# A change to a kernel

A Trainium2 kernel in raw Bass. Each change is traced through the code before it is run; then its result is given, and at the end why.

## The inputs

From the reference program:

~~~python
kernel_name = 'mk_perceiver_d1_seqx_r2_6fbb17'
~~~

The reference program's inputs, by name, type and shape:

~~~text
x: float32 [4, 128, 512]
ctx_1024: float32 [4, 2048, 512]
L0_xattn_w_proj: float32 [512, 512]
L0_xattn_b_proj: float32 [512]
L0_attn_norm_w: float32 [512]
L0_attn_W_in: float32 [512, 192]
L0_attn_b_in: float32 [192]
L0_attn_W_x: float32 [64, 64]
L0_attn_b_x: float32 [64]
L0_attn_W_dt: float32 [64, 64]
L0_attn_b_dt: float32 [64]
L0_attn_W_out: float32 [64, 512]
L0_attn_b_out: float32 [512]
L0_ffn_gate_w: float32 [8, 512]
L0_ffn_gate_bias: float32 [8]
L0_ffn_w1: float32 [8, 512, 512]
L0_ffn_w3: float32 [8, 512, 512]
L0_ffn_w2: float32 [8, 512, 512]
L0_ffn_sw1: float32 [1024, 512]
L0_ffn_sw3: float32 [1024, 512]
L0_ffn_sw2: float32 [512, 1024]
~~~

## The kernel

This version passes the check below. Parts that the changes do not touch are left out, as marked.

~~~python
import concourse.bass as bass
from concourse import mybir
import numpy as np
F32 = mybir.dt.float32
I32 = mybir.dt.int32
F16 = mybir.dt.float16
U32 = mybir.dt.uint32
ALU = mybir.AluOpType
ACT = mybir.ActivationFunctionType
AX = mybir.AxisListType
P = 128
B = 4
D = 512
C = D // P
S = 2048
J = S // P
HD = 32
HG = P // HD
G = B * C
T = B * P
ST = 64
E = 8
K_TOP = 2
HS = J // 2
MB = HG * HG
KS = 3 * HD
KM = KS + 2
SC = float(HD) ** -0.5
EPS = 1e-5
WS = 16.0
NB = K_TOP * T // P + E - 1
NV = NB - E
STAGES = ([("shared", 0, it) for it in range(C)] + [("shared", 1, 0)] + [("block", k, 0) for k in range(NB)]
          + [("shared", 1, it) for it in range(1, C)])
FRONT = C + 1
STAGE_OF = {(kind, a, it): n for n, (kind, a, it) in enumerate(STAGES)}
def stage_of_block(k):
    return STAGE_OF["block", k, 0]
def seq_of_block(k):
    return 1 if k == 0 else k + 2
def seq_of_stage(n):
    kind, a, _ = STAGES[n]
    return seq_of_block(a) if kind == "block" else 2 * a
def home_of(q):
    return {0: 0, 1: 1, 2: 2}.get(q, (q - 1) % 2)
def splits_at(n):
    kind, k, it = STAGES[n]
    if kind == "shared":
        return {0: [(1, 0), (1, 1)], 1: [(1, 2), (2, 0)], 2: [(2, 2), (2, 1)], 3: [(3, 0)],
                4: [(3, 1), (3, 2)]}.get(n, [])
    return ([(seq_of_block(k + 1), m) for m in (1, 2) if 0 < k < NB - 1]
            + [(seq_of_block(k + 2), 0) for _ in range(1) if k + 2 < NB])
def build_program(nc, t, out):
    sb = nc.alloc_sbuf_tensor
    scoped = []
    def temp(name, shape, dt):
        h = nc.sbuf_tensor(name, shape, dt)
        scoped.append(h)
        return h.__enter__()
    x = sb("x_tok", [P, B, D], F32)
    xn = sb("xn", [P, B, D], F32)
    big = sb("ao_wproj", [P, 2 * B, D], F32)
    ao = big[:, 0:B, :].rearrange("p b (c n) -> p (b c) n", c=C)
    wproj = big[:, B:2 * B, :]
    yg = big
    xr = wproj.bitcast(F16)
    win = sb("win", [P, C, 4 * ST], F32)
    normw = sb("normw", [P, C], F32)
    biases = sb("biases", [P, 2, D], F32)
    bproj, bout, zero = biases[:, 0, :], biases[:, 1, :], biases[:, 0, :]
    wx = sb("wx", [P, 2 * ST], F32)
    wout = sb("wout", [P, D], F32)
    cols = sb("cols", [P, 4], F32)
    eps = sb("eps", [P, 2], F32)
    gwt = sb("gwt", [P, C, E], F32)
    gbias = sb("gbias", [P, B, E], F32)
    iota = sb("iota", [P, E], F32)
    starts = sb("slot_starts", [P, E], F32)
    upper = sb("upper", [P, P], F32)
    one = sb("one", [P, P], F32)
    trih = sb("trih", [P, 2, P], F16)
    idf = sb("idf", [P, P], F32)
    idh = sb("idh", [P, P], F16)
    wst = sb("wst", [P, 2, 3, C, D], F32)
    mv = sb("mv", [P, B, 2], F32)
    st6 = sb("st6", [P, B, 6], F32)
    lnv = sb("lnv", [P, 4, B], F32)
    gwh = sb("gwh", [P, C, 2 * E], F16)
    lgs = sb("lgs", [P, 6, B, E], F32)
    top = sb("top", [P, B, 8], F32)
    topi = sb("topi", [P, B, 8], U32)
    topf = sb("topf", [P, B, 8], F32)
    r1 = sb("r1", [P, 3, B], F32)
    oneh = sb("oneh", [P, K_TOP, B, E], F32)
    selh = sb("selh", [P, B, E], F16)
    rk = sb("rk", [P, 4, B, E], F32)
    ex = sb("ex", [P, 6, E], F32)
    exb = sb("exb", [P, NV, E], F32)
    exo = sb("exo", [P, NV], F32)
    exi = sb("exi", [P, NV], I32)
    posf = sb("posf", [P, K_TOP, B], F32)
    posu = sb("posu", [P, K_TOP, B], U32)
    gk = sb("gk", [P, K_TOP, B], F32)
    kt = temp("kt", [P, 2, HG, S // 4], F32)
    kh = temp("kh", [P, 2, HG, S // 4], F16)
    kl = temp("kl", [P, 2, HG, S // 4], F16)
    kstk = temp("kstk", [KM, 2, HG, S], F16)
    v = temp("v", [P, 2, J, P], F32)
    pt = temp("pt", [P, 4, 2, HG, P], F32)
    ps2 = temp("ps2", [P, 4, HG, P], F32)
    xs = temp("xs", [P, 2, HG, KM], F16)
    q1 = temp("q1", [KS, 2, HG, P], F16)
    q2 = temp("q2", [KM, 2, HG, P], F16)
    mx = temp("mx", [P, HG, HG], F32)
    negm = temp("negm", [P, HG, 2], F32)
    rden = temp("rden", [P, P], F32)
    ones = temp("ones", [P, HD], F32)
    for h in reversed(scoped):
        h.__exit__(None, None, None)
    scoped.clear()
    ws = temp("ws", [P, 3, 2, 3, C, D], F16)
    xh = temp("xh", [P, C, T], F16)
    xl = temp("xl", [P, C, T], F16)
    xt = temp("xt", [P, 2, 2 * C, P], F16)
    hf = temp("hf", [P, 2, T], F32)
    hh = temp("hh", [P, 2, T], F16)
    hl = temp("hl", [P, 2, T], F16)
    x1 = temp("x1", [P, B, D], F32)
    x2 = temp("x2", [P, B, D], F32)
    for h in reversed(scoped):
        h.__exit__(None, None, None)
    scoped.clear()
    temp("first_slot", [P, 2 * 3 * C * D], F16)
    hn = temp("scan_hn", [P, B, D], F32)
    hnT = temp("scan_hnT", [P, C, T], F32)
    uz = temp("scan_uz", [P, T], F32)
    sg = temp("scan_sg", [P, T], F32)
    ut = temp("scan_ut", [P, T], F32)
    dt_ = temp("scan_dt", [P, T], F32)
    aa = temp("scan_a", [P, T], F32)
    bb = temp("scan_b", [P, T], F32)
    hsn = temp("scan_h", [P, T], F32)
    yst = temp("scan_y", [P, T], F16)
    wo = temp("scan_wo", [P, 2, D], F16)
    for h in reversed(scoped):
        h.__exit__(None, None, None)
    scoped.clear()
    xs_rows = nc.dram_tensor("xs_rows", (NB * P, 2 * D), F16, kind="Internal").ap()
    ys_rows = nc.dram_tensor("ys_rows", (NB * P, D), F32, kind="Internal").ap()
    xg, ye = x[:, 0:3, :].bitcast(F16), xn[:, 0:2, :]
    sil = win[:, :, :].rearrange("p (h c) n -> p h (c n)", h=2)
    bank = nc.alloc_psum_tensor("bank", [P, 8, 512], F32)
    def half_bank(n):
        return bank[:, n, :].bitcast(F16)
    sem = nc.alloc_semaphore
    consts = sem("consts_loaded")
# ... lines 157 to 226 left out
    xs_zero = sem("slot_rows_zeroed")
    xs_in = sem("tokens_scattered")
    xr_hi = sem("token_rows_high")
    xr_lo = sem("token_rows_low")
# ... lines 231 to 234 left out
    y_st = [sem("block_out_stored_0"), sem("block_out_stored_1")]
    yg_in = [sem(f"expert_rows_gathered_{b}") for b in range(B)]
    eps_set = sem("eps_set")
    wo_hi = sem("w_out_high")
    wo_lo = sem("w_out_low")
    w_hi = [sem(f"w{m}_hi") for m in range(3)]
    w_lo = [sem(f"w{m}_lo") for m in range(3)]
    a_ready = sem("up_gate_ready")
    b_ready = sem("up_value_ready")
    sil_done = sem("silu_done")
    mul_done = sem("mul_done")
    h_hi = sem("h_hi")
    h_lo = sem("h_lo")
    down_done = sem("down_done")
    y_ready = sem("mixture_ready")
    x3_done = sem("x3_done")
    stored = sem("stored")
    MAXIMA = (range(4, 8), range(8, 13), range(13, MB), range(0, 4))
    def block_of(k):
        h, k = divmod(k, 2 * HG)
        return k // 2, 2 * h + k % 2
    def queries_of(j):
        q = xn[:, :, :].rearrange("p b (c n) -> p (b c) n", c=C)[:, j, :].rearrange("p (a d) -> p a d", a=HG)
        return q, xs[:, j % 2, :, :]
    def maxima_in(i, p):
        j = i + 1 + p // 3
        return [(j, k) for k in MAXIMA[p] if j < G]
    def scores_in(i, p):
        return [n for n in (HS * i + 2 * p + 2, HS * i + 2 * p + 3) if n < HS * G]
    CONSTS = [(wproj[:, :, :], "wproj"), (win[:, :, :], "win"), (normw[:, :], "normw"), (bproj[:, :], "bproj"),
              (bout[:, :], "bout"), (wx[:, :], "wx"), (wout[:, :], "wout"), (cols[:, :], "cols"),
              (gwt[:, :, :], "gwt"), (gbias[:, :, :], "gbias"), (iota[:, :], "iota"), (idf[:, :], "idf")]
    block = nc.Block()
    blk = block.__enter__()
    @blk.sync
    def _(sp):
        def load_k(j):
            if j >= 2:
                sp.wait_ge(split_lo, j - 1)
            sp.dma_start(kt[:, j % 2, :, :], t["keysT"][j]).then_inc(kt_in[j % 2], 16)
        def load_v(j):
            if j >= 2:
                sp.wait_ge(pv_done, HS * (j - 1))
            sp.dma_start(v[:, j % 2, :, :], t["vals"][j]).then_inc(v_in[j % 2], 16)
        def copies(j, h, src, rows):
            for row in rows:
                for q in (2 * h, 2 * h + 1):
                    sp.dma_start(kstk[row:row + HD, j % 2, :, q * S // 4:(q + 1) * S // 4],
                                 src[q * HD:(q + 1) * HD, j % 2, :, :]).then_inc(k_rep[j % 2][h], 16)
        def stack(j, h):
            sp.wait_ge(split_lo, j + 1)
            if j >= 2:
                sp.wait_ge(st_done, HS * (j - 2) + HS // 2 * (h + 1))
            copies(j, h, kh, (0, 2 * HD))
            copies(j, h, kl, (HD,))
        sp.dma_start(x[:, 0, :], t["x"][:, 0, :]).then_inc(x0_in, 16)
        load_k(0)
        sp.dma_start(idh[:, :], t["idh"]).then_inc(id_in, 16)
        sp.dma_start(kstk[KS:KM, :, :, :], t["ones"]).then_inc(id_in, 16)
        sp.dma_start(x[:, 1:B, :], t["x"][:, 1:B, :]).then_inc(x_in, 16)
        load_k(1)
        sp.wait_ge(split_hi, 2)
        copies(0, 0, kh, (0, 2 * HD))
        sp.wait_ge(lo_dve, 1)
        sp.wait_ge(split_lo, 1)
        copies(0, 0, kl, (HD,))
        stack(0, 1)
        stack(1, 0)
        load_k(2)
        load_v(0)
        stack(1, 1)
        load_k(3)
        for i in range(G):
            if i + 4 < G:
                load_k(i + 4)
            if i + 1 < G:
                load_v(i + 1)
            if i + 2 < G:
                stack(i + 2, 0)
                stack(i + 2, 1)
            if i == G - 3:
                for dst, name in CONSTS:
                    sp.dma_start(dst, t[name]).then_inc(consts, 16)
            if i == G - 2:
                for u in range(2):
                    for m in range(3):
                        sp.dma_start(wst[:, u, m, :, :], t["ffw"][2 * u, m]).then_inc(w_in[u][m], 16)
        sp.wait_ge(zero_set, 1)
        for k in range(NB):
            sp.dma_start(xs_rows[k * P:(k + 1) * P, :], zero[:, :].bitcast(F16)).then_inc(xs_zero, 16)
        def load_w(q, m, expert):
            sp.wait_ge(w_lo[m], q - 1)
            sp.dma_start(wst[:, q % 2, m, :, :], t["ffw"][expert, m]).then_inc(w_in[q % 2][m], 16)
        for m in range(3):
            load_w(2, m, 1)
        for m in range(3):
            load_w(3, m, 3)
        for k, m in ((2, 0), (2, 2), (2, 1), (3, 0), (3, 1), (3, 2), (4, 0)):
            load_w(seq_of_block(k), m, 2 + k)
        sp.wait_ge(ove_ready, 1)
        over = [sp.value_load(exi[0:1, j:j + 1], min_val=0, max_val=E - 1) for j in range(NV)]
        def expert_of(k):
            return 2 + k if k < E else over[k - E] + 2
        for k in range(4, NB):
            load_w(seq_of_block(k), 1, expert_of(k))
            load_w(seq_of_block(k), 2, expert_of(k))
            if k + 1 < NB:
                load_w(seq_of_block(k + 1), 0, expert_of(k + 1))
        for b in range(B):
            sp.wait_ge(x3_done, b + 1)
            sp.dma_start(out[b], x1[:, b, :]).then_inc(stored, 16)
        sp.wait_ge(stored, 16 * B)
    NC = 16 * len(CONSTS)
    @blk.scalar
    def _(act):
        def split_keys(j, h):
            heads = slice(h * HG // 2, (h + 1) * HG // 2)
            if h == 0:
                act.wait_ge(kt_in[j % 2], 16 * (j // 2 + 1))
                if j >= 2:
                    for half in range(2):
                        act.wait_ge(k_rep[j % 2][half], 16 * 6 * (j // 2))
            act.activation(kh[:, j % 2, heads, :].rearrange("p a s -> p (a s)"),
                           kt[:, j % 2, heads, :].rearrange("p a s -> p (a s)"), ACT.Copy).then_inc(split_hi, 1)
        def root(ready, count, b0, b1):
            act.wait_ge(ready, count)
            act.activation(lnv[:, 0, b0:b1], mv[:, b0:b1, 1], ACT.Sqrt, bias=eps[:, 0:1]).then_inc(roots, 1)
        def take_queries(j):
            act.wait_ge(qT_ready, j + 1)
            if j >= 2:
                act.wait_ge(m_ready, MB * (j - 1))
            act.activation(q1[:, j % 2, :, :], half_bank(6 + (j + 1) % 2)[0:KS, 512:1024]
                           .rearrange("k (a t) -> k a t", a=HG), ACT.Copy).then_inc(q1_done, 1)
        def take_shifted(j):
            act.wait_ge(sh_ready, j + 1)
            if j >= 2:
                act.wait_ge(st_done, HS * (j - 1))
            act.activation(q2[:, j % 2, :, :], half_bank(6 + j % 2)[0:KM, 512:1024]
                           .rearrange("k (a t) -> k a t", a=HG), ACT.Copy).then_inc(q2_done, 1)
        def queries_high(j):
            q, z = queries_of(j)
            act.wait_ge(xn_done, j // C + 1)
            if j >= 2:
                act.wait_ge(sh_ready, j - 1)
            act.activation(z[:, :, 0:2 * HD].rearrange("p a (r d) -> p a r d", r=2),
                           q.unsqueeze(2).broadcast_to([P, HG, 2, HD]), ACT.Copy).then_inc(xs_hi, 1)
        def exponent(n):
            act.wait_ge(st_done, n + 1)
            if n >= 4:
                act.wait_ge(pv_done, n - 3)
                act.wait_ge(add_done, n - 3)
            act.activation(pt[:, n % 4, :, :, :].rearrange("p j a t -> p (j a t)"),
                           bank[:, 2 * (n % 2):2 * (n % 2) + 2, :].rearrange("p j n -> p (j n)"),
                           ACT.Exp, scale=SC).then_inc(exp_done, 1)
        for h in range(2):
            split_keys(0, h)
        act.wait_ge(eps_set, 2)
        root(ln1_var, 1, 0, 1)
        queries_high(0)
        queries_high(1)
        for h in range(2):
            split_keys(1, h)
        root(ln1_var, B, 1, B)
        take_queries(0)
        take_queries(1)
        for h in range(2):
            split_keys(2, h)
        take_shifted(0)
        exponent(0)
        exponent(1)
        queries_high(2)
        for i in range(G):
            for p in range(HS // 2):
                for n in scores_in(i, p):
                    exponent(n)
                if p == 1 and i + 2 < G:
                    take_queries(i + 2)
                if p < 2 and i + 3 < G:
                    split_keys(i + 3, p)
                if p == 2 and i + 1 < G:
                    take_shifted(i + 1)
                if p == 3 and i + 3 < G:
                    queries_high(i + 3)
        def split_first(m):
            act.wait_ge(w_in[0][m], 16)
            act.activation(ws[:, 0, 0, m, :, :].rearrange("p c n -> p (c n)"),
                           wst[:, 0, m, :, :].rearrange("p c n -> p (c n)"), ACT.Copy, scale=WS).then_inc(w_hi[m], 1)
        def split_high(q, m):
            act.wait_ge(w_in[q % 2][m], 16 * (q // 2 + 1))
            if q >= 3:
                before = C - 1 if q == 3 else stage_of_block(q - 4)
                act.wait_ge((a_ready, b_ready, down_done)[m], before + 1)
            act.activation(ws[:, home_of(q), 0, m, :, :].rearrange("p c n -> p (c n)"),
                           wst[:, q % 2, m, :, :].rearrange("p c n -> p (c n)"), ACT.Copy, scale=WS)\
                .then_inc(w_hi[m], 1)
        def copy_high(b):
            act.wait_ge(h3T_ready, b + 1)
            act.activation(xh[:, :, b * P:(b + 1) * P], bank[:, b, :].rearrange("p (c n) -> p c n", c=C),
                           ACT.Copy).then_inc(xh_done, 1)
        def copy_normed(b):
            act.wait_ge(hnT_ready, b + 1)
            act.activation(hnT[:, :, b * P:(b + 1) * P], bank[:, 4 + b, :].rearrange("p (c n) -> p c n", c=C),
                           ACT.Copy).then_inc(hnT_act, 1)
# ... lines 438 to 446 left out
        act.wait_ge(consts, NC)
        act.activation(wo[:, 0, :], wout[:, :], ACT.Copy, scale=WS).then_inc(wo_hi, 1)
        copy_normed(B - 1)
        split_first(1)
# ... lines 451 to 468 left out
        def silu(n):
            act.wait_ge(a_ready, n + 1)
            if n >= 2:
                act.wait_ge(mul_done, n - 1)
            act.activation(sil[:, n % 2, :], bank[:, 6 if n == 1 else 4, :], ACT.Silu, scale=1.0 / WS)\
                .then_inc(sil_done, 1)
        def hidden_high(n):
            act.wait_ge(mul_done, n + 1)
            if n >= 2:
                act.wait_ge(down_done, n - 1)
            act.activation(hh[:, n % 2, :], hf[:, n % 2, :], ACT.Copy).then_inc(h_hi, 1)
        def copy_out(k):
            act.wait_ge(down_done, stage_of_block(k) + 1)
            if k >= 2:
                act.wait_ge(y_st[k % 2], 16 * (k // 2))
            act.activation(ye[:, k % 2, :], bank[:, 7, :], ACT.Copy, scale=1.0 / WS).then_inc(ye_done, 1)
        for n, (kind, k, it) in enumerate(STAGES):
            todo = splits_at(n)
            silu(n)
            for q, m in todo[:1]:
                split_high(q, m)
            hidden_high(n)
            if n > 0 and STAGES[n - 1][0] == "block":
                copy_out(STAGES[n - 1][1])
            for q, m in todo[1:]:
                split_high(q, m)
    @blk.gpsimd
    def _(pool):
        def split_keys(j, a):
            if a % 2 == 0:
                pool.wait_ge(split_hi, 2 * j + a // 2 + 1)
            low = pool.tensor_tensor(kl[:, j % 2, a, :], kt[:, j % 2, a, :], kh[:, j % 2, a, :], ALU.subtract)
            if a == HG - 1:
                low.then_inc(split_lo, 1)
# ... lines 503 to 507 left out
        def queries_low(j):
            q, z = queries_of(j)
            pool.wait_ge(xs_hi, j + 1)
            pool.tensor_tensor(z[:, :, 2 * HD:KS], q, z[:, :, 0:HD], ALU.subtract).then_inc(xs_lo, 1)
# ... lines 512 to 519 left out
        def pair_sum(n):
            pool.wait_ge(exp_done, n + 1)
            if n >= 4:
                pool.wait_ge(den_done, n - 3)
            pool.tensor_tensor(ps2[:, n % 4, :, :], pt[:, n % 4, 0, :, :], pt[:, n % 4, 1, :, :], ALU.add)\
                .then_inc(add_done, 1)
        def add_bias():
            pool.wait_ge(xn_done, B)
            pool.wait_ge(consts, NC)
            for b in range(B):
                pool.tensor_tensor(x[:, b, :], x[:, b, :], bproj[:, :], ALU.add).then_inc(xb_done, 1)
        for i in range(G):
            for hs in range(HS):
# ... lines 533 to 541 left out
        for b in range(B):
            pool.wait_ge(x1_done, b + 1)
            pool.tensor_tensor(x2[:, b, :], x1[:, b, :], bout[:, :], ALU.add).then_inc(x1b_done, 1)
        for b in range(B):
            pool.wait_ge(h_done, b + 1)
            pool.wait_ge(x1b_done, b + 1)
            pool.tensor_tensor(x2[:, b, :], x2[:, b, :], xn[:, b, :], ALU.add).then_inc(x2p_done, 1)
        for b in range(B):
            pool.wait_ge(xr_hi, b + 1)
            pool.tensor_tensor(xr[:, b, D:2 * D], xn[:, b, :], xr[:, b, 0:D], ALU.subtract).then_inc(xr_lo, 1)
        def load_x(k):
            if k >= 3:
                pool.wait_ge(xt_ready, k - 2)
            pool.dma_start(xg[:, k % 3, :], xs_rows[k * P:(k + 1) * P, :]).then_inc(xg_in[k % 3], 16)
        def store_y(k):
            pool.wait_ge(ye_done, k + 1)
            pool.dma_start(ys_rows[k * P:(k + 1) * P, :], ye[:, k % 2, :]).then_inc(y_st[k % 2], 16)
        pool.wait_ge(pos_ready, 1)
        pool.wait_ge(xs_zero, 16 * NB)
        pool.wait_ge(xr_lo, B)
        for b in range(B):
            for k in range(K_TOP):
                pool.indirect_dma_start(xs_rows, bass.IndirectOffsetOnAxis(posu[:, k, b:b + 1], 0), xr[:, b, :], None)\
                    .then_inc(xs_in, 16)
        pool.wait_ge(xs_in, 16 * K_TOP * B)
        for k in range(3):
            load_x(k)
        for k in range(NB):
            if k + 3 < NB:
                load_x(k + 3)
            if k > 0:
                store_y(k - 1)
        store_y(NB - 1)
        for k in range(2):
            pool.wait_ge(y_st[k], 16 * ((NB + 1 - k) // 2))
        for b in range(B):
            for k in range(K_TOP):
                pool.indirect_dma_start(yg[:, K_TOP * b + k, :], None, ys_rows,
                                        bass.IndirectOffsetOnAxis(posu[:, k, b:b + 1], 0)).then_inc(yg_in[b], 16)
    @blk.vector
    def _(dve):
        links = [0]
        def link(ins):
            links[0] += 1
            ins.then_inc(chain, 1)
            dve.wait_ge(chain, links[0])
        def stats(src, b, done):
            link(dve.bn_stats(st6[:, b, :], src[:, b, :]))
            dve.bn_aggr(mv[:, b, :], st6[:, b, :]).then_inc(done, 1)
        def take_max(j, k):
            a, q = block_of(k)
            dve.wait_ge(m_ready, MB * j + k + 1)
            dve.tensor_reduce(mx[:, a, q:q + 1], bank[:, 4 + k % 2, :], AX.X, ALU.max).then_inc(m_taken, 1)
        def shift(j):
            dve.wait_ge(m_taken, MB * (j + 1))
            z = xs[:, j % 2, :, :]
            dve.tensor_reduce(z[:, :, KS:KS + 1], mx[:, :, :], AX.X, ALU.max, negate=True).then_inc(mx_step, 1)
            dve.tensor_reduce(negm[:, :, 0:1], mx[:, :, :], AX.X, ALU.max, negate=True).then_inc(mx_step, 1)
            dve.wait_ge(mx_step, 4 * j + 1)
            dve.tensor_reduce(negm[:, :, 1:2], z[:, :, KS:KS + 1], AX.X, ALU.max, negate=True).then_inc(mx_step, 1)
            dve.wait_ge(mx_step, 4 * j + 3)
            with nc.allow_low_precision(reason="the sum of two terms is exact and rounded once"):
                dve.tensor_reduce(z[:, :, KS + 1:KM], negm[:, :, :], AX.X, ALU.add).then_inc(mx_step, 1)
        def invert(i):
            dve.wait_ge(den_done, HS * (i + 1))
            if i > 0:
                dve.wait_ge(o_free, i)
            dve.reciprocal(rden[:, :], bank[:, 6 + i % 2, P:2 * P]).then_inc(o_rd, 1)
        def divide(i):
            dve.wait_ge(o_rd, i + 1)
            dve.tensor_tensor(ao[:, i, :], bank[:, 6 + i % 2, 0:P], rden[:, :], ALU.mult).then_inc(o_free, 1)
        def first_norm(b0, b1):
            for b in range(b0, b1):
                stats(x, b, ln1_var)
        def first_normed(b0, b1):
            link(dve.reciprocal(lnv[:, 2, b0:b1], lnv[:, 0, b0:b1]))
            for b in range(b0, b1):
                dve.tensor_scalar(xn[:, b, :], x[:, b, :], mv[:, b, 0:1], lnv[:, 2, b:b + 1], ALU.subtract,
                                  ALU.mult).then_inc(xn_done, 1)
        dve.wait_ge(x0_in, 16)
        first_norm(0, 1)
# ... lines 623 to 637 left out
        def scale_win():
            dve.wait_ge(consts, NC)
            for c in range(C):
                dve.tensor_scalar(win[:, c, :], win[:, c, :], normw[:, c:c + 1], None, ALU.mult)\
                    .then_inc(win_done, 1)
        for i in range(G):
# ... lines 644 to 655 left out
        def split_low(q, m):
            dve.wait_ge(w_hi[m], q + 1)
            dve.scalar_tensor_tensor(ws[:, home_of(q), 1, m, :, :].rearrange("p c n -> p (c n)"),
                                     wst[:, q % 2, m, :, :].rearrange("p c n -> p (c n)"), WS,
                                     ws[:, home_of(q), 0, m, :, :].rearrange("p c n -> p (c n)"),
                                     ALU.mult, ALU.subtract).then_inc(w_lo[m], 1)
        dve.wait_ge(xb_done, B)
        for b in range(B):
            dve.wait_ge(proj_done, b + 1)
            dve.tensor_tensor(x1[:, b, :], bank[:, b, :], x[:, b, :], ALU.add).then_inc(x1_done, 1)
            dve.wait_ge(x1_done, b + 1)
            stats(x1, b, ln2_var)
            dve.wait_ge(roots, 4 + 2 * b)
            link(dve.reciprocal(lnv[:, 2:4, b:b + 1], lnv[:, 0:2, b:b + 1]))
            dve.tensor_scalar(hn[:, b, :], x1[:, b, :], mv[:, b, 0:1], lnv[:, 3, b:b + 1], ALU.subtract, ALU.mult)\
                .then_inc(hn_done, 1)
            dve.tensor_scalar(xn[:, b, :], x1[:, b, :], mv[:, b, 0:1], lnv[:, 2, b:b + 1], ALU.subtract, ALU.mult)\
                .then_inc(h_done, 1)
        dve.wait_ge(one_set, 2)
        dve.tensor_scalar(starts[:, :], iota[:, :], float(P), None, ALU.mult)
        link(dve.tensor_tensor_scan(upper[:, :], one[:, :], idf[:, :], 0.0, ALU.mult, ALU.add))
        dve.tensor_tensor(trih[:, 0, :], upper[:, :], idf[:, :], ALU.subtract).then_inc(tri_done, 1)
        dve.wait_ge(wo_hi, 1)
        dve.scalar_tensor_tensor(wo[:, 1, :], wout[:, :], WS, wo[:, 0, :], ALU.mult, ALU.subtract).then_inc(wo_lo, 1)
        link(dve.tensor_copy(gwh[:, :, 0:E], gwt[:, :, :]))
        dve.tensor_tensor(gwh[:, :, E:2 * E], gwt[:, :, :], gwh[:, :, 0:E], ALU.subtract).then_inc(gw_split, 1)
        split_low(0, 0)
        split_low(0, 1)
        dve.wait_ge(dt_done, 1)
        link(dve.tensor_scalar(aa[:, :], dt_[:, :], -1.0, 1.0, ALU.mult, ALU.add))
        dve.wait_ge(ut_done, 1)
        link(dve.tensor_tensor(bb[:, :], dt_[:, :], ut[:, :], ALU.mult))
        for b in range(B):
            part = slice(b * P, (b + 1) * P)
            scan = dve.tensor_tensor_scan(hsn[:, part], aa[:, part], bb[:, part], 0.0, ALU.mult, ALU.add)
        link(scan)
        dve.wait_ge(sg_done, 1)
        for n in range(2):
            part = slice(n * T // 2, (n + 1) * T // 2)
            dve.tensor_tensor(yst[:, part], hsn[:, part], sg[:, part], ALU.mult)
            link(dve.tensor_tensor(aa[:, part], hsn[:, part], sg[:, part], ALU.mult))
            dve.tensor_tensor(yst[ST:2 * ST, part], aa[ST:2 * ST, part], yst[ST:2 * ST, part], ALU.subtract)\
                .then_inc(y_done, 1)
        def third_norm(b):
            dve.wait_ge(roots, 11 + b)
            link(dve.reciprocal(lnv[:, 2, b:b + 1], lnv[:, 0, b:b + 1]))
            dve.tensor_scalar(xn[:, b, :], x2[:, b, :], mv[:, b, 0:1], lnv[:, 2, b:b + 1], ALU.subtract,
                              ALU.mult).then_inc(h3_done, 1)
        def split_tokens(b):
            dve.wait_ge(xh_done, b + 1)
            dve.tensor_tensor(xl[:, :, b * P:(b + 1) * P], bank[:, b, :].rearrange("p (c n) -> p c n", c=C),
                              xh[:, :, b * P:(b + 1) * P], ALU.subtract).then_inc(xl_done, 1)
        for b in range(B):
            dve.wait_ge(scan_out, b + 1)
            dve.wait_ge(x2p_done, b + 1)
            dve.scalar_tensor_tensor(x2[:, b, :], bank[:, 4 + b, :], 1.0 / WS, x2[:, b, :], ALU.mult, ALU.add)\
                .then_inc(x2_done, 1)
            dve.wait_ge(x2_done, b + 1)
            stats(x2, b, ln3_var)
            if b > 0:
                third_norm(b - 1)
            if b > 1:
                split_tokens(b - 2)
        third_norm(B - 1)
        split_tokens(B - 2)
        split_tokens(B - 1)
        split_low(0, 2)
        dve.wait_ge(log_ready, 1)
        lg = bank[:, 0, 0:B * E].rearrange("p (b e) -> p b e", b=B)
        def over_e(col):
            return r1[:, col, :].unsqueeze(2).broadcast_to([P, B, E])
        link(dve.tensor_reduce(r1[:, 0, :], lg, AX.X, ALU.max))
        dve.tensor_tensor(lgs[:, 0, :, :], lg, over_e(0), ALU.subtract).then_inc(log_sub, 1)
        def choose_experts():
            dve.wait_ge(log_exp, 1)
            link(dve.tensor_reduce(r1[:, 1, :], lgs[:, 1, :, :], AX.X, ALU.add))
            link(dve.reciprocal(r1[:, 2, :], r1[:, 1, :]))
            link(dve.tensor_tensor(lgs[:, 2, :, :], lgs[:, 1, :, :], over_e(2), ALU.mult))
            link(dve.tensor_tensor(lgs[:, 3, :, :], lgs[:, 2, :, :], gbias[:, :, :], ALU.add))
            for b in range(B):
                link(dve.max(top[:, b, :], lgs[:, 3, b, :]))
                link(dve.max_index(topi[:, b, :], top[:, b, :], lgs[:, 3, b, :]))
            link(dve.tensor_copy(topf[:, :, :], topi[:, :, :]))
            for k in range(K_TOP):
                last = dve.tensor_tensor(oneh[:, k, :, :], iota[:, :].unsqueeze(1).broadcast_to([P, B, E]),
                                         topf[:, :, k:k + 1].broadcast_to([P, B, E]), ALU.is_equal)
            link(last)
            dve.tensor_tensor(selh[:, :, :], oneh[:, 0, :, :], oneh[:, 1, :, :], ALU.add).then_inc(sel_done, 1)
        def place_tokens():
            ranks = bank[:, 1, 0:B * E].rearrange("p (b e) -> p b e", b=B)
            total = bank[:, 1, B * E:(B + 1) * E]
            limits, order = starts[:, 1:4], iota[:, 0:NV]
            def per_token(row):
                return row.unsqueeze(1).broadcast_to([P, B, E])
            dve.wait_ge(rank_ready, 1)
            link(dve.tensor_tensor(ex[:, 0:3, :], total.unsqueeze(1).broadcast_to([P, 3, E]),
                                   limits.unsqueeze(2).broadcast_to([P, 3, E]), ALU.is_gt))
            link(dve.tensor_reduce(ex[:, 3, :], ex[:, 0:3, :].rearrange("p j e -> p e j"), AX.X, ALU.add))
            dve.tensor_scalar(rk[:, 1, :, :], ranks, float(P), None, ALU.is_ge)
            link(dve.tensor_tensor_scan(ex[:, 4, :], one[:, 0:E], ex[:, 3, :], 0.0, ALU.mult, ALU.add))
            link(dve.tensor_tensor(ex[:, 5, :], ex[:, 4, :], ex[:, 3, :], ALU.subtract))
            link(dve.tensor_scalar(ex[:, 5, :], ex[:, 5, :], float(P), float((E - 1) * P), ALU.mult, ALU.add))
            link(dve.tensor_tensor(ex[:, 5, :], ex[:, 5, :], starts[:, :], ALU.subtract))
            dve.tensor_tensor(rk[:, 0, :, :], ranks, per_token(starts[:, :]), ALU.add)
            link(dve.tensor_tensor(rk[:, 1, :, :], rk[:, 1, :, :], per_token(ex[:, 5, :]), ALU.mult))
            link(dve.tensor_tensor(rk[:, 0, :, :], rk[:, 0, :, :], rk[:, 1, :, :], ALU.add))
            for k in range(K_TOP):
                last = dve.tensor_tensor(rk[:, 2 + k, :, :], rk[:, 0, :, :], oneh[:, k, :, :], ALU.mult)
            link(last)
            link(dve.tensor_reduce(posf[:, :, :], rk[:, 2:4, :, :], AX.X, ALU.add))
            dve.tensor_copy(posu[:, :, :], posf[:, :, :]).then_inc(pos_ready, 1)
            link(dve.tensor_tensor(exb[:, :, :], ex[:, 4, :].unsqueeze(1).broadcast_to([P, NV, E]),
                                   order.unsqueeze(2).broadcast_to([P, NV, E]), ALU.is_le))
            link(dve.tensor_reduce(exo[:, :], exb[:, :, :], AX.X, ALU.add))
            dve.tensor_scalar(exi[:, :], exo[:, :], float(E - 1), None, ALU.min).then_inc(ove_ready, 1)
            for k in range(K_TOP):
                last = dve.tensor_tensor(rk[:, k, :, :], lgs[:, 2, :, :], oneh[:, k, :, :], ALU.mult)
            link(last)
            link(dve.tensor_reduce(gk[:, :, :], rk[:, 0:2, :, :], AX.X, ALU.add))
        def gated(n):
            dve.wait_ge(sil_done, n + 1)
            dve.wait_ge(b_ready, n + 1)
            dve.scalar_tensor_tensor(hf[:, n % 2, :], bank[:, 7 if n == 1 else 5, :], 1.0 / WS, sil[:, n % 2, :],
                                     ALU.mult, ALU.mult).then_inc(mul_done, 1)
        def hidden_low(n):
            dve.wait_ge(h_hi, n + 1)
            dve.tensor_tensor(hl[:, n % 2, :], hf[:, n % 2, :], hh[:, n % 2, :], ALU.subtract).then_inc(h_lo, 1)
        def slots(k):
            dve.wait_ge(xt_ready, k + 1)
            if k >= 2:
                dve.wait_ge(b_ready, stage_of_block(k - 2) + 1)
            dve.tensor_copy(xt[:, k % 2, :, :], half_bank(6).rearrange("p (c n) -> p c n", c=2 * C)).then_inc(xt_done, 1)
        choose_experts()
        for n, (kind, k, it) in enumerate(STAGES):
            todo = splits_at(n)
            gated(n)
            if n == 0:
                place_tokens()
            for q, m in todo[:1]:
                split_low(q, m)
            hidden_low(n)
            if n == FRONT - 1:
                slots(0)
                slots(1)
            if kind == "block" and k + 2 < NB:
                slots(k + 2)
            for q, m in todo[1:]:
                split_low(q, m)
        for b in range(B):
            dve.wait_ge(yg_in[b], 16 * K_TOP)
            link(dve.scalar_tensor_tensor(x2[:, b, :], yg[:, K_TOP * b, :], gk[:, 0, b:b + 1], x2[:, b, :], ALU.mult,
                                          ALU.add))
            link(dve.scalar_tensor_tensor(x2[:, b, :], yg[:, K_TOP * b + 1, :], gk[:, 1, b:b + 1], x2[:, b, :],
                                          ALU.mult, ALU.add))
        for b in range(B):
            dve.wait_ge(y_ready, b + 1)
            dve.scalar_tensor_tensor(x1[:, b, :], bank[:, b, :], 1.0 / WS, x2[:, b, :], ALU.mult, ALU.add)\
                .then_inc(x3_done, 1)
    @blk.tensor
    def _(pe):
        def queries(j):
            pe.wait_ge(xs_lo, j + 1)
            if j >= 3:
                pe.wait_ge(o_free, j - 2)
            for a in range(HG):
                mm = pe.transpose(half_bank(6 + (j + 1) % 2)[0:KS, 512 + a * P:512 + (a + 1) * P],
                                  xs[:, j % 2, a, 0:KS], idh[:, :])
            mm.then_inc(qT_ready, 1)
        def max_scores(j, k):
            a, q = block_of(k)
            if k == 0:
                pe.wait_ge(q1_done, j + 1)
            if k % (2 * HG) == 0:
                pe.wait_ge(k_rep[j % 2][k // (2 * HG)], 16 * 6 * (j // 2 + 1))
            if j > 0 or k >= 2:
                pe.wait_ge(m_taken, MB * j + k - 1)
            pe.matmul(bank[:, 4 + k % 2, :], q1[:, j % 2, a, :], kstk[0:KS, j % 2, a, q * 512:(q + 1) * 512],
                      start=True, stop=True).then_inc(m_ready, 1)
        def shifted(j):
            pe.wait_ge(mx_step, 4 * j + 4)
            pe.wait_ge(q1_done, min(j + 2, G))
            for a in range(HG):
                mm = pe.transpose(half_bank(6 + j % 2)[0:KM, 512 + a * P:512 + (a + 1) * P], xs[:, j % 2, a, :],
                                  idh[:, :])
            mm.then_inc(sh_ready, 1)
        def scores(n):
            i, hs = divmod(n, HS)
            if hs == 0:
                pe.wait_ge(q2_done, i + 1)
            if n >= 2:
                pe.wait_ge(exp_done, n - 1)
            for j in range(2):
                tile = 2 * hs + j
                for a in range(HG):
                    mm = pe.matmul(bank[:, 2 * (n % 2) + j, a * P:(a + 1) * P],
                                   kstk[:, i % 2, a, tile * P:(tile + 1) * P], q2[:, i % 2, a, :],
                                   start=True, stop=True)
            mm.then_inc(st_done, 1)
        def values(n):
            i, hs = divmod(n, HS)
            pe.wait_ge(exp_done, n + 1)
            if hs == 0:
                pe.wait_ge(v_in[i % 2], 16 * (i // 2 + 1))
                if i >= 2:
                    pe.wait_ge(o_free, i - 1)
            for j in range(2):
                tile = 2 * hs + j
                for a in range(HG):
                    mm = pe.matmul(bank[a * HD:(a + 1) * HD, 6 + i % 2, 0:P], v[:, i % 2, tile, a * HD:(a + 1) * HD],
                                   pt[:, n % 4, j, a, :], start=(tile == 0), stop=(tile == J - 1),
                                   skip_group_check=True)
            mm.then_inc(pv_done, 1)
        def denominators(n):
            i, hs = divmod(n, HS)
            pe.wait_ge(add_done, n + 1)
            for a in range(HG):
                mm = pe.matmul(bank[a * HD:(a + 1) * HD, 6 + i % 2, P:2 * P], ones[:, :], ps2[:, n % 4, a, :],
                               start=False, stop=(hs == HS - 1), skip_group_check=True)
            mm.then_inc(den_done, 1)
        pe.wait_ge(ones_set, 1)
        pe.wait_ge(id_in, 32)
        queries(0)
        queries(1)
        for k in range(MB):
            max_scores(0, k)
        shifted(0)
        def first_products(i, p):
            tenants = maxima_in(i, p)
            for j, k in tenants[0:2]:
                max_scores(j, k)
            for a, n in enumerate(scores_in(i, p)):
                scores(n)
                if p == 1 and a == 0 and i + 2 < G:
                    queries(i + 2)
                for j, k in tenants[2 + a:3 + a]:
                    max_scores(j, k)
            for j, k in tenants[4:]:
                max_scores(j, k)
        def second_products(i, p):
            done = [HS * i + 2 * p, HS * i + 2 * p + 1]
            for n in (done[0] - 2, done[1] - 2):
                if n >= 0:
                    denominators(n)
            for n in done:
                values(n)
        first_products(-1, 3)
        for i in range(G):
            for p in range(3):
                first_products(i, p)
                second_products(i, p)
            if i + 1 < G:
                shifted(i + 1)
            tenants = maxima_in(i, 3)
# ... lines 909 to 919 left out
        def project(b):
            pe.wait_ge(o_free, C * (b + 1))
            for c in range(C):
                mm = pe.matmul(bank[:, b, :], ao[:, C * b + c, :], wproj[:, c, :], start=(c == 0), stop=(c == C - 1))
            mm.then_inc(proj_done, 1)
        def transpose_normed(b):
            pe.wait_ge(hn_done, b + 1)
            for c in range(C):
                mm = pe.transpose(bank[:, 4 + b, c * P:(c + 1) * P], hn[:, b, c * P:(c + 1) * P], idf[:, :])
            mm.then_inc(hnT_ready, 1)
        def scan_in(b0, b1, n, columns, ready):
            pe.wait_ge(hnT_act, b1)
            part = slice(b0 * P, b1 * P)
            for c in range(C):
                mm = pe.matmul(bank[:, n, part], win[:, c, columns], hnT[:, c, part], start=(c == 0),
                               stop=(c == C - 1))
            mm.then_inc(ready, 1)
        UZ, GG = slice(0, 2 * ST), slice(2 * ST, 4 * ST)
# ... lines 938 to 958 left out
        for b in range(B):
# ... lines 960 to 962 left out
            mm.then_inc(scan_out, 1)
        def up(n, it, tokens=slice(0, T), last=True):
            part = slice(it * P, (it + 1) * P)
            home = home_of(seq_of_stage(n))
            for m in range(2):
# ... lines 968 to 976 left out
        def up_block(n, k):
            home = home_of(seq_of_stage(n))
            pe.wait_ge(xt_done, k + 1)
            for m in range(2):
                pe.wait_ge(w_lo[m], seq_of_stage(n) + 1)
                for it in range(C):
                    part = slice(it * P, (it + 1) * P)
                    o = bank[:, 4 + m, part]
                    for c in range(C):
# ... lines 986 to 990 left out
        def transpose_slots(k):
            pe.wait_ge(xg_in[k % 3], 16 * (k // 3 + 1))
            pe.wait_ge(xt_done, k) if k else pe.wait_ge(mul_done, 2)
            for c in range(2 * C):
                mm = pe.transpose(half_bank(6)[:, c * P:(c + 1) * P], xg[:, k % 3, c * P:(c + 1) * P], idh[:, :])
            mm.then_inc(xt_ready, 1)
        def transpose_tokens(b):
            pe.wait_ge(h3_done, b + 1)
            for c in range(C):
                mm = pe.transpose(bank[:, b, c * P:(c + 1) * P], xn[:, b, c * P:(c + 1) * P], idf[:, :])
            mm.then_inc(h3T_ready, 1)
        FIRST, SECOND = slice(0, T // 2), slice(T // 2, T)
# ... lines 1003 to 1035 left out
        def down(n):
            kind, k, it = STAGES[n]
            home = home_of(seq_of_stage(n))
            pe.wait_ge(w_lo[2], seq_of_stage(n) + 1)
            pe.wait_ge(h_lo, n + 1)
            if kind == "shared":
                for b in range(B):
                    part = slice(b * P, (b + 1) * P)
                    pe.matmul(bank[:, b, :], hh[:, n % 2, part], ws[:, home, 0, 2, it, :], start=(n == 0), stop=False,
                              skip_group_check=True)
                    pe.matmul(bank[:, b, :], hh[:, n % 2, part], ws[:, home, 1, 2, it, :], start=False, stop=False,
                              skip_group_check=True)
                    mm = pe.matmul(bank[:, b, :], hl[:, n % 2, part], ws[:, home, 0, 2, it, :], start=False,
                                   stop=(n == len(STAGES) - 1), skip_group_check=True)
                    if n == len(STAGES) - 1:
                        mm.then_inc(y_ready, 1)
                if n < len(STAGES) - 1:
                    mm.then_inc(down_done, 1)
                return
            pe.wait_ge(ye_done, k) if k else pe.wait_ge(mul_done, 2)
            for it in range(C):
                part = slice(it * P, (it + 1) * P)
                pe.matmul(bank[:, 7, :], hh[:, n % 2, part], ws[:, home, 0, 2, it, :], start=(it == 0), stop=False)
                pe.matmul(bank[:, 7, :], hh[:, n % 2, part], ws[:, home, 1, 2, it, :], start=False, stop=False)
                mm = pe.matmul(bank[:, 7, :], hl[:, n % 2, part], ws[:, home, 0, 2, it, :], start=False,
                               stop=(it == C - 1))
            mm.then_inc(down_done, 1)
        ranks()
        for n, (kind, k, it) in enumerate(STAGES):
            if n < 2:
                continue
            pe.wait_ge(mul_done, n if n > 2 else 1)
            if kind == "shared":
                up(n, it)
            else:
                up_block(n, k)
            if n == 2:
                pe.wait_ge(pos_ready, 1)
                down(0)
            if n == FRONT - 1:
                transpose_slots(0)
            down(n - 1)
            if n == FRONT - 1:
                transpose_slots(1)
            if kind == "block" and k + 2 < NB:
                transpose_slots(k + 2)
        down(len(STAGES) - 1)
    block.__exit__(None, None, None)
def kernel(**inputs):
    import concourse.bacc as bacc
# ... lines 1086 to 1088 left out
    def rows(w):
        w = w.reshape(*w.shape[:-2], w.shape[-2] // P, P, w.shape[-1])
        return np.moveaxis(w, -2, -3)
    def spread(row):
        return np.broadcast_to(row, (P, *row.shape))
    w1 = np.concatenate([a["ffn_sw1"].reshape(2, D, D), a["ffn_w1"]])
    w3 = np.concatenate([a["ffn_sw3"].reshape(2, D, D), a["ffn_w3"]])
# ... lines 1096 to 1125 left out
    for name, arr in arrays.items():
        arr = np.ascontiguousarray(arr)
        feed[f"in_{name}"] = arr
        aps[name] = nc.dram_tensor(f"in_{name}", arr.shape, mybir.dt.from_np(arr.dtype), kind="ExternalInput").ap()
    out = nc.dram_tensor("out_0", (B, P, D), F32, kind="ExternalOutput").ap()
    build_program(nc, aps, out)
    r = run_bass_kernel_spmd(nc, [feed], core_ids=[0])
    return r.results[0]["out_0"]
~~~

## The check

Each version is built for the chip and then run in the instruction-level simulator with its race detector on. The run must end, and the outputs must be finite and agree with the reference within bounds. A version can fail by a data race, a semaphore race, a deadlock, NaN or inf, wrong values, a read of memory that it has not written, or a refusal by the build. The simulator fills memory that was never written with NaN and refuses most reads of bytes that still belong to an earlier tile. The race detector takes semaphore waits and drains, with what follows from them, as order. Queue order serves between TensorE's matmuls and transposes, except in the row-tile case below; on another engine it does not order a compute instruction's write after an earlier compute instruction's read, whatever the distance. It also counts as data races, when nothing orders them, two engines on one PSUM bank and 32-partition quadrant, reads included; two matmuls from different row tiles of one tiling mode into one bank and quadrant; and two Pool instructions in which different Q7 cores both read or both write the same 16 partitions, the cores being counted from each operand's start partition. A wait on an engine's compute instruction covers its earlier compute instructions. Most reads of SBUF or PSUM bytes last written under another tensor's name are refused, padding included.

## Change 1, to the kernel above

~~~diff
--- before.py
+++ after.py
@@ -30,9 +30,9 @@
 WS = 16.0
 NB = K_TOP * T // P + E - 1
 NV = NB - E
-STAGES = ([("shared", 0, it) for it in range(C)] + [("shared", 1, 0)] + [("block", k, 0) for k in range(NB)]
-          + [("shared", 1, it) for it in range(1, C)])
-FRONT = C + 1
+STAGES = ([("shared", 0, it) for it in range(C)] + [("block", k, 0) for k in range(NB)]
+          + [("shared", 1, it) for it in range(C)])
+FRONT = C
 STAGE_OF = {(kind, a, it): n for n, (kind, a, it) in enumerate(STAGES)}
 def stage_of_block(k):
     return STAGE_OF["block", k, 0]
@@ -46,9 +46,8 @@
 def splits_at(n):
     kind, k, it = STAGES[n]
     if kind == "shared":
-        return {0: [(1, 0), (1, 1)], 1: [(1, 2), (2, 0)], 2: [(2, 2), (2, 1)], 3: [(3, 0)],
-                4: [(3, 1), (3, 2)]}.get(n, [])
-    return ([(seq_of_block(k + 1), m) for m in (1, 2) if 0 < k < NB - 1]
+        return {1: [(1, 0)], 2: [(1, 1), (2, 0)], 3: [(2, 1), (2, 2), (1, 2), (3, 0)]}.get(n, [])
+    return ([(seq_of_block(k + 1), m) for m in (1, 2) if k < NB - 1]
             + [(seq_of_block(k + 2), 0) for _ in range(1) if k + 2 < NB])
 def build_program(nc, t, out):
     sb = nc.alloc_sbuf_tensor
@@ -327,6 +326,7 @@
             sp.dma_start(wst[:, q % 2, m, :, :], t["ffw"][expert, m]).then_inc(w_in[q % 2][m], 16)
         for m in range(3):
             load_w(2, m, 1)
+        sp.wait_ge(xs_in, 16 * K_TOP * B)
         for m in range(3):
             load_w(3, m, 3)
         for k, m in ((2, 0), (2, 2), (2, 1), (3, 0), (3, 1), (3, 2), (4, 0)):
@@ -786,14 +786,30 @@
                 dve.wait_ge(b_ready, stage_of_block(k - 2) + 1)
             dve.tensor_copy(xt[:, k % 2, :, :], half_bank(6).rearrange("p (c n) -> p c n", c=2 * C)).then_inc(xt_done, 1)
         choose_experts()
+        def combine(b):
+            dve.wait_ge(yg_in[b], 16 * K_TOP)
+            link(dve.scalar_tensor_tensor(x2[:, b, :], yg[:, K_TOP * b, :], gk[:, 0, b:b + 1], x2[:, b, :], ALU.mult,
+                                          ALU.add))
+            link(dve.scalar_tensor_tensor(x2[:, b, :], yg[:, K_TOP * b + 1, :], gk[:, 1, b:b + 1], x2[:, b, :],
+                                          ALU.mult, ALU.add))
+        def finish(b):
+            dve.wait_ge(y_ready, b + 1)
+            dve.scalar_tensor_tensor(x1[:, b, :], bank[:, b, :], 1.0 / WS, x2[:, b, :], ALU.mult, ALU.add)\
+                .then_inc(x3_done, 1)
         for n, (kind, k, it) in enumerate(STAGES):
             todo = splits_at(n)
+            if n == len(STAGES) - 1:
+                for b in range(B):
+                    combine(b)
             gated(n)
+            if n < 2:
+                hidden_low(n)
             if n == 0:
                 place_tokens()
             for q, m in todo[:1]:
                 split_low(q, m)
-            hidden_low(n)
+            if n >= 2:
+                hidden_low(n)
             if n == FRONT - 1:
                 slots(0)
                 slots(1)
@@ -802,15 +818,7 @@
             for q, m in todo[1:]:
                 split_low(q, m)
         for b in range(B):
-            dve.wait_ge(yg_in[b], 16 * K_TOP)
-            link(dve.scalar_tensor_tensor(x2[:, b, :], yg[:, K_TOP * b, :], gk[:, 0, b:b + 1], x2[:, b, :], ALU.mult,
-                                          ALU.add))
-            link(dve.scalar_tensor_tensor(x2[:, b, :], yg[:, K_TOP * b + 1, :], gk[:, 1, b:b + 1], x2[:, b, :],
-                                          ALU.mult, ALU.add))
-        for b in range(B):
-            dve.wait_ge(y_ready, b + 1)
-            dve.scalar_tensor_tensor(x1[:, b, :], bank[:, b, :], 1.0 / WS, x2[:, b, :], ALU.mult, ALU.add)\
-                .then_inc(x3_done, 1)
+            finish(b)
     @blk.tensor
     def _(pe):
         def queries(j):
~~~

### Trace

1. The hunks in order.
   - `STAGES` and `FRONT`: ("shared",1,0) moves behind the blocks and `FRONT` goes from 5 to 4. With NB = 15 the stages are shared 0 at n=0..3, blocks at n=4..18 and shared 1 at n=19..22.
   - `splits_at`: a new order of the weight splits (`ws`, `wst`, `w_hi`, `w_lo`).
   - SP: `sp.wait_ge(xs_in, 16 * K_TOP * B)` comes before the q=3 loads.
   - DVE: `combine` and `finish` replace the tail, and `combine` runs before `gated(22)` (`x2`, `yg`, `gk`, `bank[0..3]`, `y_ready`, `x3_done`).
   - DVE: `hidden_low` moves ahead of `place_tokens` for n < 2 (`hl`, `h_lo`).

2. Sequence numbers. `seq_of_stage` gives q=0 for shared 0, q=2 for shared 1, q=1 for block 0 and q=k+2 for later blocks. Homes in `ws` are q0→0, q1→1, q2→2, q3→0, q4→1, q5→0. Home 2 has a single tenant, so shared 1 may start late without its weights being overwritten. The staging slot in `wst` is q % 2.

3. Does each w_hi[m]/w_lo[m] still count q in ascending order? The new split lists are n=1: (1,0); n=2: (1,1),(2,0); n=3: (2,1),(2,2),(1,2),(3,0); block k=0: (3,1),(3,2),(4,0); k=1: (4,1),(4,2),(5,0).
   - m=0: 0,1,2,3,4. Ascending.
   - m=1: 0,1,2,3,4. Ascending.
   - m=2: 0, **2, 1**, 3, 4. Here q=2 is split before q=1, so every threshold on `w_hi[2]` and `w_lo[2]` around 2 and 3 needs a check.

4. The m=2 values at n=3, on ACT. `split_high(2,2)` waits `w_in[0][2] >= 32`; `load_w(2,2)` needs only `w_lo[2] >= 1`, given by `split_low(0,2)`. It leaves w_hi[2]=2. `split_high(1,2)` waits `w_in[1][2] >= 16` and leaves w_hi[2]=3.
   On DVE, `split_low(2,2)` waits `w_hi[2] >= 3`, so both high halves are done; it reads wst[:,0,2] and raises w_lo[2] to 2. `split_low(1,2)` waits `w_hi[2] >= 2`, already met. It reads wst[:,1,2] and ws home 1, writes the home 1 low half, and raises w_lo[2] to 3.

5. Can PE read home 1 too early? `down(4)` (block 0, q=1) waits `w_lo[2] >= 2`, which `split_low(2,2)` now meets. It also waits `h_lo >= 5`, raised by `hidden_low(4)`, which stands behind `split_low(1,2)` on the DVE queue. A wait on an engine's compute instruction covers its earlier compute instructions, so the low half is ordered. The high half is ordered through the w_hi wait on DVE. That read is safe.

6. Can SP refill slot 1 too early? `load_w(3, 2, 3)` is
   `sp.wait_ge(w_lo[m], q - 1)`, so w_lo[2] >= 2, followed by
   `sp.dma_start(wst[:, q % 2, m, :, :], ...)`, a write of wst[:,1,2].
   The threshold is meant to say that q=1, the last tenant of slot 1, has been split. In the new order the value 2 comes from `split_low(2,2)`, which read slot 0. `split_low(1,2)`, the reader of wst[:,1,2], raises the value only to 3. Does any other SP wait cover it?
   - `load_w(3,0)` waits w_lo[0] >= 2, from (1,0) at n=1.
   - `load_w(3,1)` waits w_lo[1] >= 2, from (1,1) at n=2.
   - The added `xs_in` wait counts Pool scatters, which depend on `pos_ready` (DVE at n=0), `xs_zero` and `xr_lo`. All of these lie ahead of n=3.
   - `w_in` adds nothing, since SP never waits on it.
   None is behind `split_low(1,2)`. So the DMA writing wst[:,1,2] and the DVE instruction reading wst[:,1,2] have no order between them, on every schedule. In practice the DMA is released as `split_low(1,2)` is about to run. The Trainium skill states in its DMA page that the completion semaphore and a wait by the issuer are what a kernel author has for ordering, and here the wait names the wrong instruction.

7. The ACT read in `split_high(1,2)` of the same bytes: `split_low(2,2)` waited w_hi[2] >= 3, so the w_lo[2]=2 seen by SP follows that read. Only the DVE read is exposed. The later `load_w(4,2)` waits w_lo[2] >= 3, which follows both q=2 and q=1, so slot 0 is safe.

8. Does a deadlock come first? SP reaches q=3 after xs_in = 128. That needs `place_tokens` at n=0, whose `rank_ready` comes from PE's `ranks()` (body left out), issued before the n >= 2 loop. `hidden_low(0)` ahead of it needs `h_hi >= 1`, and ACT issues `hidden_high(0)` right after `silu(0)`, with no split at n=0. No cycle there.
   At n=3 DVE runs `split_low(2,1)`, `hidden_low(3)`, `slots(0)`, `slots(1)`. PE issues up(3), `transpose_slots(0)`, down(2), `transpose_slots(1)`; down(2) needs h_lo >= 3, already given. Then (2,2) and (1,2) wait on ACT, whose inputs were loaded without any q=3 transfer. ACT's (3,0) needs w_in[1][0] >= 32 from `load_w(3,0)`, which is free by then. At n=4 `split_high(3,2)` needs down_done >= 4, from down(3), which needs h_lo >= 4. The race point is therefore reached.

9. Reuse of homes. q=3 waits on `C - 1` + 1 = 4 of a_ready, b_ready and down_done, the last use of shared 0 at n=3. q=4 waits on stage_of_block(0)+1 = 5 and q=5 on 6. These match the new stage numbers.

10. The tail. `combine(b)` before `gated(22)` waits `yg_in[b] >= 32`. The gathers need the block stores, and the last `copy_out(14)` is issued on ACT at n=19 after down(18). PE's down(22) waits on DVE, but nothing in the gathers waits on stages 20 to 22, so no cycle forms. `finish` keeps its `y_ready` waits. `up_block` is partly left out and changes nothing in this finding.

11. Weighing: the one fault found is certain, an unordered DMA write against a DVE read of wst[:,1,2], caused by listing (2,2) before (1,2). Wrong values could follow if the refill lands early, but the race detector should report the pair first. The forecast is a data race.

Verdict before the run: it fails with a data race (chance of passing: 4 in 100).

### Result

The version failed with a data race.

~~~text
RaceCondition: Single-core race (core 0)
WRITE(wst) without proper synchronization with prior op READ(wst) which is DVE instruction #494, but this WRITE is only synchronized with DVE instructions through #493. The current op is SDMA packets on HWDGE queue of SP (qSPDynamicHW) engines 0,1,2,3,4,5,6,7,8,9,10,11,12,13,14,15 (#266 on engine 0).
Prior Instruction I-3400 : DVE TensorScalarPtr wait:S[w2_hi]>=2 out=[dt.float16@ws_set+22528:[[36864, 128], [1, 2048]]] in=[dt.float32@wst_set+10240:[[12288, 128], [1, 2048]], 16, dt.float16@ws_set+16384:[[36864, 128], [1, 2048]]] op0=AluOpType.mult reverse0=False op1=AluOpType.subtract reverse1=False apply_transpose=False is_tensor_scalar_addr=False is_scalar_tensor_tensor=True is_tensor_tensor_scan=False negate_second_output=False  update:S[w2_lo]++1
Current Instruction I-416 :  SP DMACopy wait:S[w2_lo]>=2 out=[dt.float32@wst_set+10240:[[12288, 128], [1, 2048]]] in=[dt.float32@in_ffw_set+2883584:[[2048, 128], [1, 2048]]] queue=qSPDynamicHW mode=Copy oob_is_err=True cce_op=AluOpType.bypass single_packet=False ant_dge_precooked=True  update:S[w2_loaded_1]+=16
~~~

## Trying a fix

Step 6 found this: current I-416 is `load_w(3, 2, 3)`, released at `w_lo[2] >= 2`, while prior I-3400 (DVE #494, only #493 covered) is `split_low(1, 2)`. The repair must make q=1 raise that 2; swapping the two entries restores every threshold, unlike patching one SP wait.

~~~diff
--- before.py
+++ after.py
@@ -47,5 +47,5 @@
     kind, k, it = STAGES[n]
     if kind == "shared":
-        return {1: [(1, 0)], 2: [(1, 1), (2, 0)], 3: [(2, 1), (2, 2), (1, 2), (3, 0)]}.get(n, [])
+        return {1: [(1, 0)], 2: [(1, 1), (2, 0)], 3: [(2, 1), (1, 2), (2, 2), (3, 0)]}.get(n, [])
     return ([(seq_of_block(k + 1), m) for m in (1, 2) if k < NB - 1]
             + [(seq_of_block(k + 2), 0) for _ in range(1) if k + 2 < NB])
~~~

ACT and DVE share the list, so `w_hi[2]` and `w_lo[2]` now count q = 0, 1, 2, 3, 4 in order. The refill of slot 1 at 2 follows the q=1 reads, and that of slot 0 at 3 follows q=2. `down(4)` waits for its own weights at 2. Neither swapped split needs a q=3 load, so no cycle appears. The remaining risk is a fault in the moved stages or tail that the race hid, perhaps in left-out lines; it seems small. Chance of passing: 88 in 100.

The patched version passed the check.

The run confirms that with `(1, 2)` listed before `(2, 2)` the race is gone and that none it hid shows in the simulator; the patched version was not run on a chip. The patch cures the fault: the value 2 again stands for q=1, with no wait added. It gives up only the early place of the `(2, 2)` split. The `xs_in` wait, the earlier `hidden_low` and the moved `combine` passed together, none tested alone. That the repair must make q=1 raise the 2 was too strong: a wait for `w_lo[2] >= 3` before `load_w(3, 2, 3)` would also put that refill after `split_low(1, 2)`; this was not run.

## Why change 1 failed

The rule that decides the case: a wait on a count stands for one particular instruction only if that instruction's increment, or one ordered after that instruction, is always among those that make up the count. `w_lo[2]` counts finished splits without naming them, so `q - 1` in `load_w` means "q - 2 has been split" only if q ascends. The kernel before the change kept this by splitting (1,2) at stage 1 and (2,2) at stage 2.

That semaphore waits make the order is the check's rule. A chip could be harmed too (not run): the Trainium skill's architecture overview calls unsynchronised concurrent access to the same memory a real hazard.

The trace in hindsight. Steps 3 and 6 decided the case, and both hold: step 3 by the order 0, 2, 1, 3, 4 for m=2, step 6 by following the value 2 to its user. Recounted: `xs_in` is 16 * 2 * 4 = 128, and the home reuse waits are 4, 5 and 6. Step 8 leaned on the left-out `ranks`; that the failing run got as far as the race settles its doubt about an earlier deadlock. Step 10's tail was not settled by that run; the patched version, which keeps the tail, passed the check.

To carry over. When a change reorders work that raises a shared counting semaphore, list the order of increments per semaphore and check for each waited value which instruction now produces it, especially where a DMA refills a staging slot on that count.
